# A change to a kernel

A Trainium2 kernel in raw Bass. Each change is traced through the code before it is run; then its result is given, and at the end why.

## The inputs

From the reference program:

~~~python
kernel_name = 'mk_decoder_postln_d1_seqx_r4_ec7d72'
~~~

The reference program's inputs, by name, type and shape:

~~~text
x: float32 [16, 256, 512]
ctx_2048: float32 [16, 256, 512]
L0_attn_Wq: float32 [512, 512]
L0_attn_bq: float32 [512]
L0_attn_Bq: float32 [16, 512]
L0_attn_Aq: float32 [512, 16]
L0_attn_Wk: float32 [512, 512]
L0_attn_bk: float32 [512]
L0_attn_Bk: float32 [16, 512]
L0_attn_Ak: float32 [512, 16]
L0_attn_Wv: float32 [512, 512]
L0_attn_bv: float32 [512]
L0_attn_Bv: float32 [16, 512]
L0_attn_Av: float32 [512, 16]
L0_attn_Wo: float32 [512, 512]
L0_attn_bo: float32 [512]
L0_attn_Bo: float32 [16, 512]
L0_attn_Ao: float32 [512, 16]
L0_xattn_Wq: float32 [256, 256]
L0_xattn_bq: float32 [256]
L0_xattn_Wk: float32 [256, 256]
L0_xattn_bk: float32 [256]
L0_xattn_Wv: float32 [256, 256]
L0_xattn_bv: float32 [256]
L0_xattn_Wo: float32 [256, 256]
L0_xattn_bo: float32 [256]
L0_ffn_w_gating: float32 [2, 512, 2048]
L0_ffn_w_linear: float32 [2048, 512]
~~~

## The kernel

This version passes the check below. Parts that the changes do not touch are left out, as marked.

~~~python
from contextlib import ExitStack
import concourse.bass as bass
from concourse import mybir
F32 = mybir.dt.float32
F32R = mybir.dt.float32r
BF16 = mybir.dt.bfloat16
FP8 = mybir.dt.float8e4
U16 = mybir.dt.uint16
U32 = mybir.dt.uint32
ALU = mybir.AluOpType
ACT = mybir.ActivationFunctionType
AX = mybir.AxisListType
P = 128
NB, L, D = 16, 256, 512
PAIRS = NB // 2
COLS = 2 * L
# ... lines 17 to 20 left out
DC = D // P
SG = P // SDH
PROBS = 5
XH, XK = 16, 16
X_SCALE = XK ** -0.5
CC = L // P
XG = P // XK
TT = D // P
# ... lines 29 to 35 left out
class Waits:
    def __init__(self, engine):
        self.engine, self.seen = engine, {}
    def wait_ge(self, sem, n):
        if n > self.seen.get(id(sem), 0):
            self.engine.wait_ge(sem, n)
            self.seen[id(sem)] = n
class Region:
    def __init__(self, nc, offset, size):
        self.nc, self.at, self.end = nc, offset, offset + size
    def sb(self, name, shape, dt):
        size = {F32: 4, F32R: 4, BF16: 2, FP8: 1}[dt]
        for n in shape[1:]:
            size *= n
        t = self.nc.alloc_sbuf_tensor_at(name, shape, dt, offset=self.at)
        self.at += -(-size // 32) * 32
        assert self.at <= self.end, (name, self.at, self.end)
        return t
class Sems:
    def __init__(self, nc, ctx, tag):
        self.nc, self.ctx, self.tag = nc, ctx, tag
    def sem(self, name):
        return self.ctx.enter_context(self.nc.semaphore(f"{self.tag}_{name}"))
# ... lines 59 to 62 left out
def self_attention_phase(nc, ctx, mem, banks, shared, a, x1_dram, f, wg_dram, wo_dram, sums_dram,
# ... lines 64 to 81 left out
    prob = r.sb("sa_prob", [P, PROBS, 2, L], F32)
# ... lines 83 to 86 left out
    ol = r.sb("sa_ol", [P, COLS], F32R)
# ... lines 88 to 105 left out
    sums = r.sb("sa_sums", [P, 16], F32)
# ... lines 107 to 110 left out
    pj, mb, eb, od = banks[0:3], banks[3:5], banks[5:7], banks[7]
    U = PAIRS * SG
    S = 2 * SG
    STACK_AT = {"q": S, "k": S + 1}
    MAX_AT = 2 * S
    TURN_AT, EXP_AT = MAX_AT + SG, MAX_AT + S
    VALUES_AT = EXP_AT + SG + 1
# ... lines 118 to 122 left out
    at = {job: n for n, job in enumerate(order)}
    last_qkv = at["k", U - 1, 0]
    bank_of = [n % 3 if n <= last_qkv else n % 2 for n in range(len(order))]
    before = [max((m for m in range(n) if bank_of[m] == bank_of[n]), default=None)
# ... lines 127 to 142 left out
    s_e, s_exp, s_av, s_od = s.sem("e"), s.sem("exp"), s.sem("av"), s.sem("od")
    s_sums, s_inv, s_back, s_den = s.sem("sums"), s.sem("inv"), s.sem("back"), s.sem("den")
    s_norm, s_oh, s_ol = s.sem("norm"), s.sem("oh"), s.sem("ol")
# ... lines 146 to 156 left out
        i, left = divmod(slot - after - S - 4, 5)
        return i if left == 0 and 0 <= i < len(f_tiles) else None
    def unit(slot, at_slot, steps=S):
        u, n = divmod(slot - at_slot, S)
        return (u, n) if 0 <= u < U and n < steps else None
    def rows_half(slot, at_slot):
        n, left = divmod(slot - at_slot, S * SG)
        return n if left == 0 and 0 <= n < PAIRS else None
    def split_chunks(slot, at_slots):
        p, left = divmod(slot + S, S * SG)
# ... lines 167 to 180 left out
    def two(n):
# ... lines 182 to 186 left out
    def high_x(act, wait, p, c):
# ... lines 188 to 190 left out
        elif p:
            wait.wait_ge(s_pj, at["k", SG * p - 1, 0] + 1)
# ... lines 193 to 207 left out
    def sync(sp):
        wait = Waits(sp)
# ... lines 210 to 213 left out
        def stack(name, u):
# ... lines 215 to 217 left out
            dst, parts = (qst, "hlh") if name == "q" else (kst, "hhl")
# ... lines 219 to 222 left out
        for half in range(2):
            sp.dma_start(sums_dram[half], inv[1:9, :]).then_inc(s_zero, 16)
        sp.dma_start(ones_dram, kst[1][96:97].bitcast(F32)).then_inc(s_zero, 16)
        for slot in SLOTS:
# ... lines 227 to 254 left out
    def gpsimd(pool):
        wait = Waits(pool)
# ... lines 257 to 267 left out
        for slot in SLOTS:
# ... lines 269 to 294 left out
            for half in range(2):
                p = rows_half(slot, S * (SG - 1 + LATE) + 8 + half)
                if p is not None:
# ... lines 298 to 311 left out
                if p is not None:
# ... lines 313 to 317 left out
    def scalar(act):
        wait = Waits(act)
        wait.wait_ge(s_bias, 64)
        for c in range(DC):
            last = act.activation(raw[:, c * P:(c + 1) * P], bv[:, c:c + 1].broadcast_to([P, P]), ACT.Copy)
        last.then_inc(s_bvx, 1)
        wait.wait_ge(s_bo, 1)
        for slot in SLOTS:
            yield
            if (un := unit(slot, EXP_AT)):
# ... lines 328 to 330 left out
                wait.wait_ge(s_av, (e - PROBS) // 4 + 1)
                act.activation(prob[:, e % PROBS, :, :], eb[e % 2][:, :], ACT.Exp, scale=S_SCALE)\
                   .then_inc(s_exp, 1)
            if (un := unit(slot, TURN_AT + 1, 1)):
# ... lines 335 to 338 left out
            if (un := unit(slot, SUMS_AT, 1)):
# ... lines 340 to 342 left out
                act.dma_start(sums[:, :], sm[0::SDH, :, :].rearrange("j b (s n) -> j (b s) n", n=16))\
                   .then_inc(s_sums, 16)
            if (un := unit(slot, SUMS_AT + 3, 1)):
# ... lines 346 to 348 left out
                act.dma_start(inv[0::SDH, :].rearrange("j (s n) -> j s n", n=16), sums[:, :])\
                   .then_inc(s_back, 16)
            if (un := unit(slot, 2, 1)):
                u = un[0]
                wait.wait_ge(s_av, 2 * SG * (u // SG - 1))
                wait.wait_ge(s_pj, at["v", u, 0] + 1)
                act.activation(v[u // SG % 2][:, u % SG, :], pj[bank_of[at["v", u, 0]]][:, :], ACT.Copy)\
                   .then_inc(s_copied, 1)
            for m, name in enumerate("qk"):
                if (un := unit(slot, 4 + 2 * m, 1)):
                    u = un[0]
                    n = at[name, u, 0]
# ... lines 361 to 364 left out
            for b in range(2):
                if (un := unit(slot, VALUES_AT + SG * b + 1, 1)):
                    u = un[0]
                    wait.wait_ge(s_av, 2 * u + b + 1)
# ... lines 369 to 372 left out
            if (un := unit(slot, SUMS_AT + 7, 1)):
                u = un[0]
                wait.wait_ge(s_norm, u + 1)
                if u:
                    wait.wait_ge(s_pj, at["o", u - 1, 3] + 1)
                act.activation(oh[:, :], oc[:, u % 2].rearrange("p b n -> p (b n)"), ACT.Copy)\
                   .then_inc(s_oh, 1)
            for half in range(2):
                p = rows_half(slot, S * (SG - 1 + LATE) + 9 + half)
                if p is not None:
                    n = 2 * p + half
                    wait.wait_ge(s_nm, n + 1)
                    for t in (0, 1):
                        x, one = xnat[:, 2 * (n % 4) + t, :], slice(2 * half + t, 2 * half + t + 1)
                        act.activation(x, x, ACT.Identity, bias=rstd[:, 2, one], scale=rstd[:, 1, one])\
# ... lines 388 to 390 left out
    def tensor(pe):
        wait = Waits(pe)
        def bank_free(n):
            if before[n] is not None:
                left(wait, before[n])
        def project_chunk(name, u, c):
            n, p = at[name, u, 0], u // SG
# ... lines 398 to 407 left out
            last = split3(pe, pj[bank_of[n]][:, :], lhs, rhs, c == 0, c == DC - 1)
            if c == DC - 1:
                last.then_inc(s_pj, 1)
            elif name == "k" and u % SG == SG - 1:
                last.then_inc(s_xfree, 1)
        def project_out(u, t):
            n, cols = at["o", u, t], slice(t * P, (t + 1) * P)
# ... lines 415 to 417 left out
            split3(pe, pj[bank_of[n]][:, :], [o[:, cols] for o in (oh, ol)],
                   [w["o"][:, u % SG, :] for w in (wh, wl)], True, True).then_inc(s_pj, 1)
        def values(u, b):
            wait.wait_ge(s_exp, S * u + SG * (b + 1))
            wait.wait_ge(s_od, 2 * u + b)
            wait.wait_ge(s_copied, 3 * (u // SG * SG + 2 * b + 1) + 1)
            for of_ones in (False, True):
                for t in range(2):
                    for j in range(SG):
                        h = (u % SG) * SG + j
                        lhs = ones[:, :] if of_ones else \
                            v[(u // SG) % 2][:, 2 * b + t, h * SDH:(h + 1) * SDH]
                        last = pe.matmul(od[32 * j:32 * j + 32, of_ones * L:(of_ones + 1) * L], lhs,
                                         prob[:, (S * u + SG * b + j) % PROBS, t, :],
                                         start=(t == 0), stop=(t == 1))
            last.then_inc(s_av, 1)
        wait.wait_ge(s_bvx, 1)
        for c in range(DC):
            last = pe.matmul(pj[0][:, :], raw[:, c * P:(c + 1) * P], prob_2k[:, c, :],
                             start=(c == 0), stop=(c == DC - 1))
        last.then_inc(s_bo, 1)
        wait.wait_ge(s_bob, 1)
        for slot in SLOTS:
            yield
            for b in range(2):
                if (un := unit(slot, VALUES_AT + SG * b, 1)):
                    values(un[0], b)
            if (un := unit(slot, EXP_AT)):
# ... lines 446 to 449 left out
                wait.wait_ge(s_exp, e - 1)
                for t in range(2):
                    last = pe.matmul(eb[e % 2][:, t * L:(t + 1) * L],
                                     k[0:97, j, b * L + t * P:b * L + (t + 1) * P],
                                     q[0:97, j, b * L:(b + 1) * L], start=True, stop=True)
                last.then_inc(s_e, 1)
            if (un := unit(slot, MAX_AT, SG)):
                u, step = un
                for n in (2 * step, 2 * step + 1):
# ... lines 459 to 462 left out
                    for t in range(2):
                        last = pe.matmul(mb[m % 2][:, t * L:(t + 1) * L],
                                         q[0:96, j, b * L + t * P:b * L + (t + 1) * P],
                                         k[0:96, j, b * L:(b + 1) * L], start=True, stop=True)
                    last.then_inc(s_mb, 1)
            if (un := unit(slot, TURN_AT, 1)):
# ... lines 469 to 474 left out
            if step < 6 and u < U:
# ... lines 476 to 479 left out
    def vector(dve):
        wait = Waits(dve)
# ... lines 482 to 485 left out
        for slot in SLOTS:
            yield
            if (un := unit(slot, MAX_AT, SG)):
# ... lines 489 to 495 left out
            if (un := unit(slot, TURN_AT, 1)):
# ... lines 497 to 501 left out
            for w, t in out_tiles(slot, 1):
                m, n = 2 * (w // SG) + t // 2, at["o", w, t]
# ... lines 504 to 515 left out
            if (un := unit(slot, SUMS_AT + 2, 1)):
                u = un[0]
                wait.wait_ge(s_sums, 16 * (u + 1))
                dve.reciprocal(sums[:, :], sums[:, :]).then_inc(s_inv, 1)
            if (un := unit(slot, SUMS_AT + 5, 1)):
# ... lines 521 to 526 left out
            if i is not None:
# ... lines 528 to 534 left out
            if i is not None:
# ... lines 536 to 538 left out
    class Left:
        def projections(wait):
            wait.wait_ge(s_pj, last_qkv + 1)
        def parts(wait):
            wait.wait_ge(s_st[(U - 1) % 3], 96 * ((U - 1) // 3 + 1))
            wait.wait_ge(s_pl, 2 * U)
        def stacks(wait, n):
            wait.wait_ge(s_e, S * (max(range(n, U, 3)) + 1))
        def values(wait):
            wait.wait_ge(s_av, 2 * U)
        def output(wait):
            wait.wait_ge(s_pj, len(order))
# ... lines 551 to 555 left out
        def bank(wait, n):
            if n < 3:
                left(wait, last_of_bank[n])
            elif n == 7:
                wait.wait_ge(s_od, 2 * U)
            elif n < 5:
                wait.wait_ge(s_mfree, len(m_order))
            elif n < 7:
                wait.wait_ge(s_exp, S * U)
# ... lines 565 to 570 left out
def merge_lora(nc, s, a, names, wh, wl, raw, lora_raw, lora, banks, load_xraw, high_x, low_x):
# ... lines 572 to 588 left out
    with nc.Block() as block:
        @block.sync
        def _(sp):
# ... lines 592 to 596 left out
            for n, name in enumerate(names):
# ... lines 598 to 604 left out
        def _(pe):
            for n in range(4):
                pe.wait_ge(s_rest["b"], n + 1)
                pe.wait_ge(s_rest["a"], n + 1)
                for c in range(DC):
                    if n:
                        pe.wait_ge(s_sum, DC * (n - 1) + c + 1)
                    pe.matmul(banks[c][:, :], lora["b"][0:3 * BLOCK, n, c * P:(c + 1) * P],
                              lora["a"][0:3 * BLOCK, n, :], start=True, stop=True).then_inc(s_pr, 1)
        @block.vector
        def _(dve):
# ... lines 616 to 618 left out
            for n, name in enumerate(names):
                dve.wait_ge(s_w[n], 16)
                for c in range(DC):
                    dve.wait_ge(s_pr, DC * n + c + 1)
                    w = raw[n][:, c, :]
                    dve.scalar_tensor_tensor(w, banks[c][:, :], LORA_SCALE, w, ALU.mult, ALU.add)\
# ... lines 625 to 641 left out
        def _(act):
# ... lines 643 to 647 left out
            for n, name in enumerate(names):
# ... lines 649 to 651 left out
                if n == 0:
                    for c in range(DC):
# ... lines 654 to 660 stand in the diff
    s = Sems(nc, ctx, "xa")
    names = ["q", "k", "v", "o"]
    groups = XH // XG
    ident, mhalf = shared["ident"], shared["mhalf"]
    r = mem("projections")
    wh = {n: r.sb(f"xa_w{n}h", [P, CC, L], F32R) for n in "qkv"}
    wl = {n: r.sb(f"xa_w{n}l", [P, CC, L], F32R) for n in "qkv"}
    xh, xl, ch, cl = (r.sb("xa_" + n, [P, CC, D], F32R) for n in ["xh", "xl", "ch", "cl"])
    craw = r.sb("xa_craw", [P, CC, D], F32)
# ... lines 670 to 672 left out
    wh["o"], wl["o"] = r.sb("xa_woh", [P, CC, L], F32R), r.sb("xa_wol", [P, CC, L], F32R)
    x1 = [r.sb(f"xa_x1_{n}", [P, CC, D], F32) for n in range(4)]
    wraw = mem("weights")
    wraw = {n: wraw.sb(f"xa_wraw_{n}", [P, CC, L], F32) for n in names}
    qst = [mem("weights").sb("xa_qst0", [P, XG // 2, D], F32R)]
    r = mem("stacks")
    for n in (1, 2):
        kst.append(r.sb(f"xa_kst{n}", [P, XG // 2, D], F32R))
        qst.append(r.sb(f"xa_qst{n}", [P, XG // 2, D], F32R))
# ... lines 682 to 692 stand in the diff
    bv = r.sb("xa_bv", [P, CC], F32)
    mneg = r.sb("xa_mneg", [P, 2, 32], F32)
    mrow = r.sb("xa_mrow", [32, 2, P], F32R)
    sums = r.sb("xa_sums", [P, SPREAD], F32)
    stats = r.sb("xa_stats", [P, CC, 6], F32)
    mv = r.sb("xa_mv", [P, CC, 2], F32)
    rstd = r.sb("xa_rstd", [P, 3, CC], F32)
    pj, ob = banks[2], banks[7]
# ... lines 701 to 739 stand in the diff
    s_ones, s_krow = [s.sem("ones0"), s.sem("ones1")], [s.sem(f"krow{n}") for n in range(3)]
    s_bo, s_boe = s.sem("bo"), s.sem("boe")
# ... lines 742 to 749 left out
    s_e, s_exp, s_av = s.sem("e"), s.sem("exp"), s.sem("av")
    s_oc = [s.sem("oc0"), s.sem("oc1")]
    s_sums, s_inv, s_back = s.sem("sums"), s.sem("inv"), s.sem("back")
    s_den = [s.sem("den0"), s.sem("den1")]
    s_o, s_of, s_oh, s_ol = s.sem("o"), s.sem("of"), s.sem("oh"), s.sem("ol")
# ... lines 755 to 758 left out
    def unit(slot, at_slot, steps=S):
        u, n = divmod(slot - at_slot, S)
        return (u, n) if 0 <= u < U and n < steps else None
    def output_half(slot, after):
        halves, left = divmod(slot - OUT_AT - after, S // 2)
        return divmod(halves, 2) if left == 0 and 0 <= halves < 2 * U else None
    def batch(slot, at_slot):
        b, left = divmod(slot - at_slot, BATCH)
        return b if left == 0 and 0 <= b < NB else None
# ... lines 768 to 772 left out
        for half in range(2):
# ... lines 774 to 782 left out
    def high_x(act, wait, b):
        wait.wait_ge(s_x1[b % 4], 16 * (b // 4 + 1))
        if b:
            wait.wait_ge(s_pj, at["q", 2 * b - 1] + 1)
        act.activation(xh[:, :, :], x1[b % 4][:, :, :], ACT.Copy).then_inc(s_hi, 1)
    def high_c(act, wait, b):
        wait.wait_ge(s_c, 16 * (b + 1))
        if b:
            wait.wait_ge(s_pj, at["v", b - 1, 1] + 1)
# ... lines 792 to 800 left out
    def sync(sp):
        wait = Waits(sp)
# ... lines 803 to 805 left out
        def stack(name, u):
# ... lines 807 to 811 left out
            elif u < 3:
                left.stacks(wait, (2, 0)[u - 1])
            dst, order = (qst, (0, 1, 0)) if name == "q" else (kst, (0, 0, 1))
            for r, m in enumerate(order):
# ... lines 816 to 836 left out
        for slot in SLOTS:
# ... lines 838 to 842 left out
            if (un := unit(slot, TURN_AT + 1, 1)):
# ... lines 844 to 850 left out
            if (un := output_half(slot, 1)):
                u, half = un
                wait.wait_ge(s_oc[half], u + 1)
# ... lines 854 to 866 stand in the diff
                (left.rounding, left.values)[half](wait)
                spread = inv_dram[half].rearrange("j (o n) -> j o n", o=1).broadcast_to([8, XK, D])
                sp.dma_start(den[half][:, :], spread).then_inc(s_den[half], 16)
            if (un := unit(slot, STACK_AT, 1)):
                stack("q", un[0])
            if (un := unit(slot, STACK_AT + 5, 1)):
                stack("k", un[0])
            if (b := batch(slot, -40)):
# ... lines 875 to 881 stand in the diff
                    sp.dma_start(rows(x2_dram, b)[:, t, :], x1[b % 4][:, t, :]).then_inc(s_out[b % 4], 16)
            for q in range(2):
                if slot == BATCH * (4 + q):
# ... lines 885 to 887 left out
            if slot == BATCH * 6:
                wait.wait_ge(s_out[0], 32)
                wait.wait_ge(s_out[1], 32)
                left.output(wait)
# ... lines 892 to 894 left out
    def gpsimd(pool):
        wait = Waits(pool)
# ... lines 897 to 901 left out
        yield
        low_c(pool, wait, 0)
# ... lines 904 to 910 stand in the diff
                    wait.wait_ge(s_pjfree, at[job] + 1)
                    if u:
                        wait.wait_ge(s_st[(u - 1) % 3], 192 * ((u - 1) // 3 + 1))
                    pool.tensor_copy(part[name][:, 0, :], raw[name][:, :]).then_inc(s_ph, 1)
# ... lines 915 to 921 stand in the diff
                    wait.wait_ge(s_ol, u)
# ... lines 923 to 933 stand in the diff
                pool.tensor_tensor(ol[:, u // 2 % 2, u % 2], of[:, :],
                                   oh[:, u // 2 % 2, u % 2].bitcast(F32), ALU.subtract)\
# ... lines 936 to 944 stand in the diff
                    wait.wait_ge(s_mv, n + 1)
                    pool.tensor_scalar(rstd[:, 0, one], mv[:, one, 1], EPS, None, ALU.add)\
# ... lines 947 to 956 left out
    def scalar(act):
        wait = Waits(act)
# ... lines 959 to 975 left out
        for t in range(CC):
# ... lines 977 to 980 left out
        for slot in SLOTS:
            yield
            if (un := unit(slot, EXP_AT)):
# ... lines 984 to 1003 stand in the diff
                    m, g = "qk".index(name), u % 2
                    wait.wait_ge(s_pj, n + 1)
                    wait.wait_ge(s_pl, 2 * u + m - 1)
                    act.activation(raw[name][:, :], pj[:, :], ACT.Identity, bias=bqk[:, m, g:g + 1])\
# ... lines 1008 to 1014 stand in the diff
                        left.parts(wait)
                    wait.wait_ge(s_pj, n + 1)
                    for half in range(2):
                        last = act.activation(
# ... lines 1019 to 1032 stand in the diff
                    wait.wait_ge(s_nm, CC * b + t + 1)
                    act.activation(x, x, ACT.Identity, bias=rstd[:, 2, one], scale=rstd[:, 1, one])\
# ... lines 1035 to 1041 stand in the diff
        def project_part(job, i):
            name, n = job[0], at[job]
            if name in "qk":
                b, g = divmod(job[1], 2)
                terms = [(slice(0, D), i, [w[name][:, i, g * P:(g + 1) * P] for w in (wh, wl)],
                          [x[:, i, :] for x in ((xh, xl) if name == "q" else (ch, cl))])]
            elif name == "v":
                b, c0 = job[1], (2 * job[2] + i) * P
                terms = [(slice(i * L, (i + 1) * L), c, [x[:, c, c0:c0 + P] for x in (ch, cl)],
                          [w[name][:, c, :] for w in (wh, wl)]) for c in range(CC)]
            else:
                b, t = job[1], job[2]
                terms = [(slice(0, D), i, [w[name][:, i, t * P:(t + 1) * P] for w in (wh, wl)],
                          [o[:, b % 2, i, :] for o in (oh, ol)])]
            if name == "o":
                wait.wait_ge(s_oh, groups * b + i + 1)
                wait.wait_ge(s_ol, groups * b + i + 1)
            else:
                wait.wait_ge(s_hi, 2 * b + (1 if name == "q" else 2))
                wait.wait_ge(s_low, 2 * b + (1 if name == "q" else 2))
            if i == 0:
                wait.wait_ge(s_boe, CC)
                wait.wait_ge(s_wl, names.index(name) + 1)
                wait.wait_ge(s_pjfree, n)
            for cols, c, lhs, rhs in terms:
                last = split3(pe, pj[:, cols], lhs, rhs, c == 0, c == CC - 1)
            if i == 1:
                last.then_inc(s_pj, 1)
        def mb_free(m):
            if mb_before[m] is None:
# ... lines 1072 to 1090 stand in the diff
        yield
        yield
        yield
# ... lines 1094 to 1096 left out
        for t in range(CC):
            for c in range(CC):
                last = pe.matmul(pj[:, t:t + 1], wraw["o"][:, c, t * P:(t + 1) * P], bv[:, c:c + 1],
                                 start=(c == 0), stop=(c == CC - 1))
        last.then_inc(s_bo, 1)
        for slot in SLOTS:
            yield
            if (un := unit(slot, EXP_AT)):
# ... lines 1105 to 1111 left out
                if eb_before[e] is None:
                    left.bank(wait, eb[e])
                else:
                    wait.wait_ge(s_exp, eb_before[e] + 1)
                pe.matmul(banks[eb[e]][:, :], kst[u % 3][rows_of, head // 2, t * P:(t + 1) * P],
                          qst[u % 3][rows_of, head // 2, :], start=True, stop=True).then_inc(s_e, 1)
            if (un := unit(slot, MAX_AT)):
                u, n = un
                m, t = m_at[un], n // 2 % TT
                rows_of = slice((n + 1) % 2 * 64, (n + 1) % 2 * 64 + XROWS)
                wait.wait_ge(s_st[u % 3], 192 * (u // 3 + 1))
# ... lines 1123 to 1140 stand in the diff
            wait.wait_ge(s_wh, names.index(n) + 1)
            dve.tensor_tensor(wl[n][:, :, :], wraw[n][:, :, :], wh[n][:, :, :].bitcast(F32),
                              ALU.subtract).then_inc(s_wl, 1)
# ... lines 1144 to 1148 left out
        for slot in SLOTS:
            yield
            if (un := unit(slot, MAX_AT)):
# ... lines 1152 to 1154 left out
                column = (n + 1) % 2 * 16 + n // 8 * 4 + n // 2 % TT
                dve.tensor_reduce(mneg[:, u % 2, column:column + 1], banks[mb[m]][:, :], AX.X, ALU.max,
                                  negate=True).then_inc(s_mfree, 1)
            if slot == 20:
                left.parts(wait)
# ... lines 1160 to 1163 left out
            if (un := unit(slot, TURN_AT, 1)):
                u = un[0]
                m = m_at[u, "turn"]
# ... lines 1167 to 1173 stand in the diff
                    x = x1[b % 4]
                    wait.wait_ge(s_boe, CC)
# ... lines 1176 to 1178 left out
                    wait.wait_ge(s_pjfree, n + 1)
                    dve.bn_stats(stats[:, t, :], x[:, t, :]).then_inc(s_bn, 1)
# ... lines 1181 to 1187 stand in the diff
    class Left:
        def projections(wait):
            wait.wait_ge(s_pj, max(at["q", U - 1], at["k", U - 1], at["v", NB - 1, 1]) + 1)
        def parts(wait):
            wait.wait_ge(s_st[(U - 1) % 3], 192 * ((U - 1) // 3 + 1))
            wait.wait_ge(s_pl, 2 * U)
# ... lines 1194 to 1202 stand in the diff
            elif n in mb:
                wait.wait_ge(s_mfree, len(m_order))
            elif n == 7:
                wait.wait_ge(s_oc[0], U)
                wait.wait_ge(s_oc[1], U)
            else:
                wait.wait_ge(s_exp, S * U)
# ... lines 1210 to 1213 left out
def ffn_phase(nc, ctx, mem, banks, shared, left, wg_dram, wo_dram, x2_dram, wg, s_wg, x2_first, s_first, out):
    s = Sems(nc, ctx, "ff")
    ident, mhalf = shared["ident"], shared["mhalf"]
    r = mem("projections")
    wg = wg + [r.sb(f"ff_wg{q}", [P, 2, DC, D], BF16) for q in range(len(wg), QUARTERS)]
    wo = r.sb("ff_wo", [P, HT, D], BF16)
    hq = [r.sb("ff_hq0", [P, HT, COLS], BF16)]
    gelu = r.sb("ff_gelu", [P, 4, COLS], BF16)
# ... lines 1222 to 1232 stand in the diff
    stats = r.sb("ff_stats", [P, 4, 6], F32)
    mv = r.sb("ff_mv", [P, 4, 2], F32)
    rstd = r.sb("ff_rstd", [P, 2, 4], F32)
    tb, gb, ub, lb = ([banks[n] for n in pair] for pair in [(3, 4), (1, 5), (6, 0), (7, 2)])
# ... lines 1237 to 1239 left out
    s_tb, s_x8, s_xq = s.sem("tb"), s.sem("x8"), s.sem("xq")
# ... lines 1241 to 1249 left out
        wait = Waits(sp)
# ... lines 1251 to 1280 left out
    def gpsimd(pool):
        wait = Waits(pool)
# ... lines 1283 to 1285 left out
        for p in range(PAIRS + 1):
            for h in range(HT):
                yield
                n = HT * p + h
                if p < PAIRS:
                    wait.wait_ge(s_hm, n + 1)
                    wait.wait_ge(s_hq, n - 3)
                    pool.tensor_tensor(total[:, n % 4, :], prod[:, n % 4, :], mag[:, n % 4, :],
# ... lines 1294 to 1303 left out
    def scalar(act):
        wait = Waits(act)
        def round_x(p, c):
# ... lines 1307 to 1309 left out
            act.activation(x8[:, c % 2, :], tb[c % 2][:, :], ACT.Copy, saturate=False)\
# ... lines 1311 to 1316 left out
            act.activation(xq[p % 2][:, c, :], x8[:, c % 2, :], ACT.Copy).then_inc(s_xq, 1)
        yield
        yield
        for c in range(DC):
            yield
            if c == 0:
                left.values(wait, 0)
# ... lines 1324 to 1337 left out
    def tensor(pe):
        wait = Waits(pe)
        def turn_x(p, c):
            wait.wait_ge(s_x2[p % 3], 16 * (p // 3 + 1))
            wait.wait_ge(s_x8, DC * p + c - 1)
            for t in range(4):
                last = pe.transpose(tb[c % 2][:, t * P:(t + 1) * P],
                                    x2[p % 3][:, t, c * P:(c + 1) * P], ident[:, :])
            last.then_inc(s_tb, 1)
        def down(p, t):
# ... lines 1348 to 1353 left out
            for h in range(HT):
                last = pe.matmul(lb[n % 2][:, :], hq[p % 2][:, h, t * P:(t + 1) * P],
                                 wo[:, h, :], start=(h == 0), stop=(h == HT - 1))
            last.then_inc(s_lb, 1)
# ... lines 1358 to 1364 left out
        for p in range(PAIRS + 1):
            for h in range(HT):
                yield
                n = HT * p + h
                if p < PAIRS:
# ... lines 1370 to 1372 left out
                    for k, banks, done, free in [(0, gb, s_gb, s_gelu), (1, ub, s_ub, s_prod)]:
# ... lines 1374 to 1376 left out
                        for c in range(DC):
                            last = pe.matmul(banks[n % 2][:, :],
                                             wg[q][:, k, c, h % 4 * P:(h % 4 + 1) * P],
                                             xq[p % 2][:, c, :],
                                             start=(c == 0), stop=(c == DC - 1))
                        last.then_inc(done, 1)
# ... lines 1383 to 1386 left out
    def vector(dve):
        wait = Waits(dve)
        def product(n):
# ... lines 1390 to 1396 left out
            dve.tensor_scalar(mag[:, n % 4, :].bitcast(U16), prod[:, n % 4, :].bitcast(U16),
                              EXPONENT_BF16, None, ALU.bitwise_and).then_inc(s_he, 1)
            wait.wait_ge(s_he, n + 1)
            dve.tensor_scalar(mag[:, n % 4, :], mag[:, n % 4, :], F8_SMALLEST, F8_ROUND,
                              ALU.max, ALU.mult).then_inc(s_hm, 1)
        def round_product(n):
# ... lines 1403 to 1405 left out
            dve.tensor_tensor(hq[n // HT % 2][:, n % HT, :], total[:, n % 4, :], mag[:, n % 4, :],
# ... lines 1407 to 1416 left out
        left.values(wait, 0)
        left.parts(wait)
        LAG = 2
        for p in range(PAIRS + 1):
            for h in range(HT):
# ... lines 1422 to 1439 left out
                elif p and p < PAIRS and h % 4 == 1 and h > 4:
# ... lines 1441 to 1448 left out
def kernel(**inputs):
# ... lines 1450 to 1467 left out
    a = {"x": give("x", x_in.reshape(-1, D)),
         "xT": give("xT", x_in.reshape(PAIRS, COLS, D).transpose(0, 2, 1))}
    lora_a = []
    for n in "qkvo":
# ... lines 1472 to 1478 left out
        lora_a.append(low)
# ... lines 1480 to 1493 left out
    out = nc.dram_tensor("out", (NB * L, D), F32, kind="ExternalOutput").ap()
    f = {"wg": give("wg", inputs["L0_ffn_w_gating"]), "wo": give("wo", inputs["L0_ffn_w_linear"])}
    build(nc, a, x, f, out)
# ... lines 1497 to 1503 stand in the diff
        turns.append(0)
        if CROSS_AT <= slot < CROSS_AT + CROSS_PRELUDE:
            turns.append(1)
        elif slot >= CROSS_SLOTS_AT:
            turns += [1] * (4 if slot < TAIL_AT else 3)
    for slot in range(turns.count(1) - CROSS_PRELUDE, steps[1] - CROSS_PRELUDE):
        beside = slot in FFN_AT or (slot > FFN_AT[-1] and (slot - FFN_AT[-1]) % 2 == 0)
        turns += [1] + [2] * beside
    return turns + [2] * (steps[2] - turns.count(2))
def build(nc, a, x, f, out):
    def scratch(name, shape, dt):
        return nc.dram_tensor(name, shape, dt, kind="Internal").ap()
    x1 = scratch("x1", (NB * L, D), F32)
    x2 = scratch("x2", (NB * L, D), F32)
    inv = scratch("inv", (2, 8, D), F32)
    one_row = scratch("one_row", (1, 4, COLS), F32)
    wg_rounded = scratch("wg_rounded", (QUARTERS, P, 2, DC, D), BF16)
    wo_rounded = scratch("wo_rounded", (P, HT, D), BF16)
    stretches, start = {}, 1152
    for name, size in [("projections", 73728), ("parts", 10240), ("stacks", 49152), ("values", 26624),
                       ("output", 20480), ("rows", 16384), ("rounding", 6144), ("sums", 12288),
                       ("weights", 8192), ("shared", 544), ("self_small", 1664), ("cross_small", 1664),
# ... lines 1526 to 1532 stand in the diff
        ctx.enter_context(nc.sbuf_tensor("arena", [P, (start - 1152) // 4], F32))
        banks = [ctx.enter_context(nc.psum_tensor(f"bank{n}", [P, 512], F32)) for n in range(8)]
        r = mem("shared")
        shared = {"ident": r.sb("ident", [P, P], F32), "mhalf": r.sb("mhalf", [P, 4], F32)}
        r = mem("rows")
        wg = [r.sb(f"wg{q}", [P, 2, DC, D], BF16) for q in range(2)]
        x2_first = mem("sums").sb("x2_first", [P, 4, D], F32)
        s = Sems(nc, ctx, "next")
        s_wg, s_first = [s.sem(f"wg{q}") for q in range(QUARTERS)], s.sem("x2_first")
        prelude, first, left, slots = self_attention_phase(
            nc, ctx, mem, banks, shared, a, x1, f, wg_rounded, wo_rounded, inv, one_row)
        then, left, more = cross_attention_phase(
            nc, ctx, mem, banks, shared, left, x, x1, x2, inv, one_row, wg_rounded, wg, s_wg, x2_first, s_first)
        last, rest = ffn_phase(
            nc, ctx, mem, banks, shared, left, wg_rounded, wo_rounded, x2, wg, s_wg, x2_first, s_first, out)
        turns = turns_of_phases([slots, more, rest])
        def program(name, engine):
            phases = [p[name](engine) for p in (first, then, last)]
# ... lines 1551 to 1571 left out
~~~

## The check

Each version is built for the chip and then run in the instruction-level simulator with its race detector on. The run must end, and the outputs must be finite and agree with the reference within bounds. A version can fail by a data race, a semaphore race, a deadlock, NaN or inf, wrong values, a read of memory that it has not written, or a refusal by the build. The simulator fills memory that was never written with NaN and refuses most reads of bytes that still belong to an earlier tile.

## Change 1, to the kernel above

~~~diff
--- before.py
+++ after.py
@@ -654,7 +654,7 @@
                         high_x(act, Waits(act), 0, c)
 XROWS = 3 * XK
 XTILES = XG * TT
-XPROBS = 12
+XPROBS = 12, 16
 SPREAD = D * 4 // P
 def cross_attention_phase(nc, ctx, mem, banks, shared, left, a, x1_dram, x2_dram, inv_dram, ones_dram, wg_dram,
                           wg, s_wg, x2_first, s_first):
@@ -682,11 +682,13 @@
     parts, values, rounding = mem("parts"), mem("values"), mem("rounding")
     v = [m.sb(f"xa_v{n}", [P, TT, 2, XH // 2, 2 * XK], F32) for n, m in enumerate([parts, r])]
     oh = r.sb("xa_oh", [P, 2, groups, D], F32R)
-    prob = values.sb("xa_prob", [P, XPROBS, D], F32)
+    prob = [values.sb(f"xa_prob{n}", [P, D], F32) for n in range(XPROBS[0])]
     oc = [rounding.sb(f"xa_oc{n}", [P, D], F32) for n in range(2)]
     den = [m.sb(f"xa_den{n}", [P, D], F32) for n, m in enumerate([rounding, values])]
     of = parts.sb("xa_of", [P, D], F32)
-    ol = mem("output").sb("xa_ol", [P, 2, groups, D], F32R)
+    output = mem("output")
+    ol = output.sb("xa_ol", [P, 2, groups, D], F32R)
+    prob += [output.sb(f"xa_prob{n}", [P, D], F32) for n in range(*XPROBS)]
     r = mem("cross_small")
     bqk = r.sb("xa_bqk", [P, 2, 2], F32)
     bo = r.sb("xa_bo", [P, CC], F32)
@@ -701,39 +703,38 @@
     U = NB * 2
     S = XTILES
     STACK_AT = 20
-    MAX_AT, TURN_AT, EXP_AT = S + 8, 2 * S + 10, 2 * S + 18
+    MAX_AT, TURN_AT, EXP_AT = S + 8, 2 * S + 10, 2 * S + 20
     BATCH = 2 * S
+    GROUP = 8
+    VALUES_AT = EXP_AT + GROUP + 2
     OUT_AT = EXP_AT + 19
     ONES_AT = 82
     PRELUDE = 5
-    part_slots = {}
+    slot_of = {}
     for u in range(U):
-        part_slots["q", u] = [S * u + 2, S * u + 6]
-        part_slots["k", u] = [S * u + 10, S * u + 14]
+        slot_of["q", u] = S * u + 2
+        slot_of["k", u] = S * u + 10
     for b in range(NB):
-        part_slots["v", b, 0] = [BATCH * b + 26, BATCH * b + 30]
-        part_slots["v", b, 1] = [BATCH * b + 50, BATCH * b + 54]
-        part_slots["o", b, 0] = [BATCH * (b + 2) + 58, BATCH * (b + 2) + 62]
-        part_slots["o", b, 1] = [BATCH * (b + 3) + 18, BATCH * (b + 3) + 22]
+        for t in range(CC):
+            slot_of["v", b, t] = BATCH * b + S * t + 26
+            slot_of["o", b, t] = BATCH * (b + 2) + S * t + 50
     for t in range(CC):
-        part_slots["o", NB - 1, t] = [BATCH * (NB + 1) + n for n in ((26, 58), (60, 62))[t]]
-    slot_of = {j: slots[-1] for j, slots in part_slots.items()}
+        slot_of["o", NB - 1, t] = BATCH * (NB + 1) + (58, 60)[t]
     at = {j: n for n, j in enumerate(sorted(slot_of, key=lambda j: slot_of[j]))}
-    parts_in, ends_in = {}, {}
-    for job in part_slots:
-        ends_in.setdefault(slot_of[job], []).append(job)
-        for i, slot in enumerate(part_slots[job]):
-            parts_in.setdefault(slot, []).append((job, i))
+    jobs_in = {}
+    for job in at:
+        jobs_in.setdefault(slot_of[job], []).append(job)
     m_order = [(S * u + MAX_AT + n, 0, (u, n)) for u in range(U) for n in range(S)]
     m_order += [(S * u + TURN_AT, 1, (u, "turn")) for u in range(U)]
     m_at = {job: n for n, (_, _, job) in enumerate(sorted(m_order, key=lambda m: m[:2]))}
-    def in_turn(count, two, three, begin):
-        at_bank = [two[n % 2] if n < begin else three[n % 3] for n in range(count)]
-        before = [max((m for m in range(max(0, n - 4), n) if at_bank[m] == at_bank[n]), default=None)
+    def in_turn(count, few, more, begin):
+        places = [few[n % len(few)] if n < begin else more[n % len(more)] for n in range(count)]
+        before = [max((m for m in range(max(0, n - 2 * len(more)), n) if places[m] == places[n]), default=None)
                   for n in range(count)]
-        return at_bank, before
+        return places, before
     mb, mb_before = in_turn(len(m_order), (3, 4), (3, 4, 1), (S + 1) * 4)
     eb, eb_before = in_turn(S * U, (5, 6), (5, 6, 0), S * 2)
+    place, prob_before = in_turn(S * U, *(range(n) for n in XPROBS), S * 2)
     SLOTS = range(max(slot_of.values()) + 12)
     s_w = {n: s.sem("w" + n) for n in names}
     s_bias, s_wh, s_wl = s.sem("bias"), s.sem("wh"), s.sem("wl")
@@ -854,13 +855,13 @@
                 wait.wait_ge(s_back, 16 * (2 * u + half))
                 sum_rows = oc[half][(1 - half) * XK::2 * XK, :].rearrange("j (s n) -> j s n", n=SPREAD)
                 sp.dma_start(sums[:, :], sum_rows).then_inc(s_sums, 16)
-            if (un := output_half(slot, 9)):
+            if (un := output_half(slot, 7)):
                 u, half = un
                 wait.wait_ge(s_inv, 2 * u + half + 1)
                 wait.wait_ge(s_den[half], 16 * u)
                 sp.dma_start(inv_dram[half][half::2, :].rearrange("j (s n) -> j s n", n=SPREAD),
                              sums[:, :]).then_inc(s_back, 16)
-            if (un := output_half(slot, 14)):
+            if (un := output_half(slot, 11)):
                 u, half = un
                 wait.wait_ge(s_back, 16 * (2 * u + half + 1))
                 wait.wait_ge(s_o, 2 * u + half - 1)
@@ -875,7 +876,7 @@
                 load_c(sp, wait, b)
             if (b := batch(slot, -27)):
                 load_x(sp, wait, b)
-            for job in ends_in.get(slot - 9, []):
+            for job in jobs_in.get(slot - 9, []):
                 if job[0] == "o":
                     _, b, t = job
                     wait.wait_ge(s_y, CC * b + t + 1)
@@ -904,7 +905,7 @@
         yield
         for slot in SLOTS:
             yield
-            for job in ends_in.get(slot - 2, []):
+            for job in jobs_in.get(slot - 2, []):
                 if job[0] in "qk":
                     name, u = job
                     n = 2 * u + "qk".index(name)
@@ -915,7 +916,7 @@
                     wait.wait_ge(s_ph, n + 1)
                     pool.tensor_tensor(part[name][:, 1, :], raw[name][:, :],
                                        part[name][:, 0, :].bitcast(F32), ALU.subtract).then_inc(s_pl, 1)
-            if (un := output_half(slot, 21)):
+            if (un := output_half(slot, 17)):
                 u, half = un
                 wait.wait_ge(s_den[half], 16 * (u + 1))
                 if half == 0:
@@ -923,11 +924,11 @@
                 left.parts(wait)
                 pool.tensor_tensor((of, oc[1])[half][:, :], oc[half][:, :], den[half][:, :], ALU.mult)\
                     .then_inc(s_o, 1)
-            if (un := unit(slot, OUT_AT + 39, 1)):
+            if (un := unit(slot, OUT_AT + 35, 1)):
                 u = un[0]
                 wait.wait_ge(s_o, 2 * u + 2)
                 pool.tensor_tensor(of[:, :], of[:, :], oc[1][:, :], ALU.add).then_inc(s_of, 1)
-            if (un := unit(slot, OUT_AT + 43, 1)):
+            if (un := unit(slot, OUT_AT + 39, 1)):
                 u = un[0]
                 wait.wait_ge(s_oh, u + 1)
                 left.output(wait)
@@ -936,9 +937,9 @@
                     .then_inc(s_ol, 1)
             if (b := batch(slot, -17)):
                 low_x(pool, wait, b)
-            if (b := batch(slot, -8)):
+            if (b := batch(slot, -2)):
                 low_c(pool, wait, b)
-            for job in ends_in.get(slot - 3, []):
+            for job in jobs_in.get(slot - 3, []):
                 if job[0] == "o":
                     _, b, t = job
                     n, one = CC * b + t, slice(t, t + 1)
@@ -984,20 +985,24 @@
                 u, n = un
                 e = S * u + n
                 wait.wait_ge(s_e, e + 1)
-                wait.wait_ge(s_av, (e - XPROBS) // 4 + 1)
-                left.values(wait)
-                act.activation(prob[:, e % XPROBS, :], banks[eb[e]][:, :], ACT.Exp, scale=X_SCALE)\
+                if prob_before[e] is not None:
+                    wait.wait_ge(s_av, prob_before[e] // GROUP + 1)
+                elif place[e] < XPROBS[0]:
+                    left.values(wait)
+                else:
+                    left.output(wait)
+                act.activation(prob[place[e]][:, :], banks[eb[e]][:, :], ACT.Exp, scale=X_SCALE)\
                    .then_inc(s_exp, 1)
             if (un := output_half(slot, 0)):
                 u, half = un
-                wait.wait_ge(s_av, S // 4 * u + 4 * half + 4)
+                wait.wait_ge(s_av, S // GROUP * u + 2 * half + 2)
                 if half == 0:
                     wait.wait_ge(s_o, 2 * u - 1)
                 else:
                     wait.wait_ge(s_of, u)
                 left.rounding(wait)
                 act.activation(oc[half][:, :], ob[:, :], ACT.Copy).then_inc(s_oc[half], 1)
-            for job in ends_in.get(slot - 1, []):
+            for job in jobs_in.get(slot - 1, []):
                 n = at[job]
                 if job[0] in "qk":
                     name, u = job
@@ -1008,7 +1013,7 @@
                        .then_inc(s_pjfree, 1)
                 elif job[0] == "v":
                     _, b, t = job
-                    wait.wait_ge(s_av, S // 4 * 2 * (b - 1))
+                    wait.wait_ge(s_av, S // GROUP * 2 * (b - 1))
                     if b % 2:
                         left.stacks(wait, 1)
                     else:
@@ -1019,14 +1024,14 @@
                             v[b % 2][:, 2 * t:2 * t + 2, half, :, half * XK:(half + 1) * XK],
                             columns(pj[:, :])[:, :, half], ACT.Copy)
                     last.then_inc(s_pjfree, 1)
-            if (un := unit(slot, OUT_AT + 41, 1)):
+            if (un := unit(slot, OUT_AT + 37, 1)):
                 u = un[0]
                 wait.wait_ge(s_of, u + 1)
                 left.stacks(wait, 1)
                 if u >= 4:
                     wait.wait_ge(s_pj, at["o", u // 2 - 2, CC - 1] + 1)
                 act.activation(oh[:, u // 2 % 2, u % 2], of[:, :], ACT.Copy).then_inc(s_oh, 1)
-            for job in ends_in.get(slot - 6, []):
+            for job in jobs_in.get(slot - 6, []):
                 if job[0] == "o":
                     _, b, t = job
                     one, x = slice(t, t + 1), x1[b % 4][:, t, :]
@@ -1035,7 +1040,7 @@
                        .then_inc(s_y, 1)
             if (b := batch(slot, -18)):
                 high_x(act, wait, b)
-            if (b := batch(slot, -9)):
+            if (b := batch(slot, -3)):
                 high_c(act, wait, b)
     def tensor(pe):
         wait = Waits(pe)
@@ -1072,19 +1077,20 @@
                 left.bank(wait, mb[m])
             else:
                 wait.wait_ge(s_mfree, mb_before[m] + 1)
-        def values(u, quad):
-            half, t = quad // 4, quad % 4
-            wait.wait_ge(s_exp, S * u + 4 * quad + 4)
+        def values(u, group):
+            half, t0 = group // 2, group % 2 * 2
+            wait.wait_ge(s_exp, S * u + GROUP * (group + 1))
             wait.wait_ge(s_pjfree, at["v", u // 2, 1] + 1)
             wait.wait_ge(s_ones[u // 2 % 2], 2)
-            if t == 0:
+            if t0 == 0:
                 wait.wait_ge(s_oc[1 - half], u + half)
                 left.bank(wait, 7)
-            for j in range(4):
-                last = pe.matmul(ob[32 * j:32 * j + 32, :],
-                                 v[(u // 2) % 2][:, t, half, 4 * (u % 2) + j, :],
-                                 prob[:, (S * u + 4 * quad + j) % XPROBS, :],
-                                 start=(t == 0), stop=(t == TT - 1))
+            for t in (t0, t0 + 1):
+                for j in range(4):
+                    last = pe.matmul(ob[32 * j:32 * j + 32, :],
+                                     v[(u // 2) % 2][:, t, half, 4 * (u % 2) + j, :],
+                                     prob[place[S * u + 16 * half + 4 * t + j]][:, :],
+                                     start=(t == 0), stop=(t == TT - 1))
             last.then_inc(s_av, 1)
         yield
         yield
@@ -1123,18 +1129,17 @@
                 mb_free(m)
                 pe.matmul(banks[mb[m]][:, :], qst[u % 3][rows_of, n // 8, t * P:(t + 1) * P],
                           kst[u % 3][rows_of, n // 8, :], start=True, stop=True).then_inc(s_mb, 1)
-            if (un := unit(slot, EXP_AT + 34, 1)):
-                values(un[0], 7)
-            if (un := unit(slot, EXP_AT + 6, S - 7)) and un[1] % 4 == 0:
-                values(un[0], un[1] // 4)
+            if (un := unit(slot, VALUES_AT)) and un[1] % GROUP == 0:
+                values(un[0], un[1] // GROUP)
             if (un := unit(slot, TURN_AT, 1)):
                 u = un[0]
                 m = m_at[u, "turn"]
                 mb_free(m)
                 wait.wait_ge(s_mfree, m_at[u, S - 1] + 1)
                 pe.transpose(banks[mb[m]][0:32, 0:P], mneg[:, u % 2, :], ident[:, :]).then_inc(s_mb, 1)
-            for job, i in parts_in.get(slot, []):
-                project_part(job, i)
+            for job in jobs_in.get(slot, []):
+                for i in range(2):
+                    project_part(job, i)
     def vector(dve):
         wait = Waits(dve)
         def low_w(n):
@@ -1167,7 +1172,7 @@
                 wait.wait_ge(s_mb, m + 1)
                 wait.wait_ge(s_row[u % 2], 32 * (u // 2))
                 dve.tensor_copy(mrow[:, u % 2, :], banks[mb[m]][0:32, 0:P]).then_inc(s_mfree, 1)
-            for job in ends_in.get(slot - 1, []):
+            for job in jobs_in.get(slot - 1, []):
                 if job[0] == "o":
                     n = at[job]
                     _, b, t = job
@@ -1181,7 +1186,7 @@
                     wait.wait_ge(s_bn, CC * b + t + 1)
                     wait.wait_ge(s_nm, CC * b + t - 1)
                     dve.bn_aggr(mv[:, t, :], stats[:, t, :]).then_inc(s_mv, 1)
-            if (un := output_half(slot, 8)):
+            if (un := output_half(slot, 6)):
                 k = 2 * un[0] + un[1]
                 wait.wait_ge(s_sums, 16 * (k + 1))
                 dve.reciprocal(sums[:, :], sums[:, :]).then_inc(s_inv, 1)
@@ -1194,9 +1199,9 @@
         def stacks(wait, n):
             wait.wait_ge(s_e, S * (max(range(n, U, 3)) + 1))
         def values(wait, n):
-            wait.wait_ge(s_av, S // 4 * 2 * (max(range(n, NB, 2)) + 1))
+            wait.wait_ge(s_av, S // GROUP * 2 * (max(range(n, NB, 2)) + 1))
         def probabilities(wait):
-            wait.wait_ge(s_av, S // 4 * U)
+            wait.wait_ge(s_av, S // GROUP * U)
         def bank(wait, n):
             if n == 2:
                 wait.wait_ge(s_pjfree, len(at))
@@ -1222,11 +1227,11 @@
     r = mem("stacks")
     hq += [r.sb("ff_hq1", [P, HT, COLS], BF16)]
     x2 = [x2_first] + [r.sb(f"ff_x2_{n}", [P, 4, D], F32) for n in range(1, 3)]
-    x8 = mem("parts").sb("ff_x8", [P, 2, COLS], FP8)
-    r = mem("output_rest")
+    r = mem("parts")
+    x8 = r.sb("ff_x8", [P, 2, COLS], FP8)
     prod = r.sb("ff_prod", [P, 4, COLS], BF16)
-    mag = r.sb("ff_mag", [P, 4, COLS], BF16)
-    xq = [m.sb(f"ff_xq{n}", [P, DC, COLS], BF16) for n, m in enumerate([r, mem("values")])]
+    mag = mem("output_rest").sb("ff_mag", [P, 4, COLS], BF16)
+    xq = [mem(where).sb(f"ff_xq{n}", [P, DC, COLS], BF16) for n, where in enumerate(["sums_rest", "values"])]
     total = mem("weights").sb("ff_total", [P, 4, COLS], F32)
     r = mem("ffn_small")
     warm = r.sb("ff_warm", [P, 4], F32)
@@ -1497,7 +1502,7 @@
     r = run_bass_kernel_spmd(nc, [arrays], core_ids=[0])
     return r.results[0]["out"].reshape(NB, L, D)
 CROSS_AT, CROSS_PRELUDE, CROSS_SLOTS_AT, TAIL_AT = 253, 5, 260, 281
-FFN_AT = [1022, 1046, 1070, 1078, 1086, 1094, 1106]
+FFN_AT = [1022, 1046, 1070, 1078, 1086, 1094, 1108]
 def turns_of_phases(steps):
     turns = []
     for slot in range(steps[0]):
@@ -1526,7 +1531,8 @@
                        ("ffn_small", 256)]:
         stretches[name] = start, size
         start += size
-    stretches["output_rest"] = stretches["output"][0] + 8192, 12288
+    stretches["output_rest"] = stretches["output"][0] + 16384, 4096
+    stretches["sums_rest"] = stretches["sums"][0] + 8192, 4096
     def mem(name):
         return Region(nc, *stretches[name])
     with ExitStack() as ctx:
~~~

### Trace

1. The hunks, in order.
   - `XPROBS = 12, 16`. `xa_prob` becomes twelve [P, D] tiles in `values` and four in `output`, behind `xa_ol`.
   - `EXP_AT` moves from 2S+18 to 2S+20. `GROUP = 8` and `VALUES_AT` are new. Each job has one slot in `slot_of`, and `jobs_in` replaces `parts_in`/`ends_in`.
   - `in_turn` is generalised and also gives `place`, `prob_before`.
   - The den, inv and output offsets become 7, 11, 17, 6, 35, 37, 39. `high_c`/`low_c` move to -3/-2.
   - `s_av` now counts groups of 8, in exp, oc, the v copies and `Left`.
   - `values` runs two t per group.
   - FFN: `prod` goes to `parts`, `mag` to `output_rest`, `xq0` to `sums_rest`. `FFN_AT` ends with 1108.

2. Space in bytes. `values` holds 12·2048 + 2048 (`den1`) = 26624 of 26624. `output` holds `ol` 8192 + 4·2048 = 16384 of 20480. `output_rest` starts at +16384 with 4096 and `mag` takes 4096. `parts` in the FFN takes 1024 + 4096 = 5120 of 10240. `sums_rest` is +8192 with 4096 and `xq0` takes 4096, ending at 12288 of 12288, behind `x2_first` at 0..8192. Everything fits.

3. Do `place` and `prob_before` protect reuse? With S=32, the first 64 use n%12, then n%16. e=12 has before 0. e=64 is place 0, and the newest earlier user is 60. e=67 has 63. e=68 is place 4 with 52, inside the window of 32. e=75 has 59. e=76..79 are places 12..15, before None, and take `left.output(wait)`. e=80 has 64. The act waits `prob_before // GROUP + 1`, exactly the group that reads the old tile, so no write comes early.

4. Can these waits deadlock? Exp e sits at slot 84+e, group k at 94+8k. In the 12-place part e=12+8k is at 96+8k against PE at 94+8k. In the 16-place part the pair is 100+8k against 94+8k. The switch is tighter: e=64 is at slot 148 and waits for `s_av` 8, which group 7 gives at PE slot 150. Before that PE issues e=64 (bank 6, before 63), e=65 (bank 0, `left.bank`) and e=66 (bank 5, before 62, `s_exp` 63). None needs exp 64. The MAX matmuls at 148..150 depend on the vector engine, whose next `output_half` step is 157. No job or turn lies there, and group 7 needs `s_exp` 64, reached at act slot 147. PE therefore gets to group 7, and act goes on.

5. Group accounting. Unit u runs groups at 94, 102, 110, 118 (+32u). The oc copies are at 103 and 119 and wait for 4u+2 and 4u+4. Group 2 waits for `s_oc[0]` u+1 (act 103), and the next unit's group 0 at 126 waits for `s_oc[1]` u+1 (act 119). The prob index 16·half+4t+j equals the old 4·quad+j. Each quadrant of `ob` sees start at t=0 and accumulates to t=3. By the Trainium skill's PSUM page, `first_mm` clears only the written quadrants, so the j groups do not disturb one another.

6. v copies. Act at 64b+27 waits for 8(b-1) groups; the last is unit 2b-3 group 3 at PE slot 64b+22. Values for unit 2b at 94+64b wait for `at["v", u // 2, 1]`, from slot 64b+58.

7. Job slots modulo 64 are q 2/34, k 10/42, v 26/58, o 50/18, all distinct. The last two are 1146 and 1148. Both parts run back to back, with i=0 start and i=1 stop. For v, each column half finishes before the next half's start. `s_pjfree` n orders bank 2.

8. Inputs. `high_c` at 64b-3 waits for v(b-1,1), PE slot 64b-6; `low_c` follows at 64b-2; k(2b) comes at 64b+10. `high_x` at 64b-18 follows q(2b-1) at 64b-30. Part reuse on pool at 32u+4 needs the stacks of u-1, issued by 32u-7. Is the later EXP too late for stack reuse? Stack u is at 32u+20, and the last exp matmul of u-3 is at 32u+19, which PE issues without needing that stack. The exact wait in `stack` is left out.

9. Output chain. Per unit: sums 104, reciprocal 109, inv 110, den 114, multiply 120, second multiply 136, add 138, oh 140, ol 142. The next unit's `of` write at 152 waits for `s_ol`; its oc copies at 135 and 151 wait for `s_o` and `s_of`, from 120 and 138. o(b,0) at 64b+178 follows ol of 2b+1 at 64b+174. oh for b at 64b+140 waits for o(b-2,1) at 64b+82. No cycle arises.

10. Hand-over from self-attention. Cross slot k≥84 follows self slot 281+(k-84)//3. Act's first exp at 84 follows self slot 281, where the last self values run. `left.output` on pool at 142 follows self slot 300 instead of 301; on act slot 160 it follows 306. `SUMS_AT` of the self phase is left out, but its last value copy is near 282 and `oh` comes seven slots after SUMS_AT, near 290. Act and pool therefore appear to have issued what the last projection needs. The old `sa_ol` bytes are read by PE, which `s_pj` of `len(order)` covers; the other tenants are not printed.

11. FFN overlays. `prod` at 0..4096 behind `x8` lies over `xa_v0` (8192 bytes), not over `of`. Vector waits `left.values(wait, 0)`, now 4·2·15 = 120, the last group of unit 29, before its loop; act has the same wait before `x8`. `mag` sits where `xq0` was, and no printed cross tile uses those bytes. `xq0` is in `sums_rest`: do old self readers remain? The sums lead through inv, den and oh/ol to PE's last self projections, long before group 120 on PE. `xq1` lies over prob 0 and 1; `probabilities` asks for 128, the right total, though its calling line is left out.

12. FFN timing. The last exp is at 84+1023 = 1107, and the last entry of `FFN_AT` is 1108, as 1106 followed 1105. The last group is at 1110, as 1108 before, so its distance to the FFN turns is unchanged. The last job is 1148 instead of 1150, and the act turn with `left.values` (1070) follows group 120 at 1046.

13. Names. `range(*XPROBS)` gives 12..15; the unpacked ranges fit `few, more, begin`. The wider window in `in_turn` still takes the newest user, so banks 3, 4, 1 and 5, 6, 0 stay guarded. No printed line uses `ends_in`, `part_slots` or the old integer `XPROBS`.

14. Weighing. No fault was found. The riskiest new access is the exp write at e=64, when the ring grows from 12 to 16; `wait.wait_ge(s_av, prob_before[e] // GROUP + 1)` closes it, and step 4 shows it can be met. What remains is the unprinted self tail and FFN waits. The forecast is a pass.

Verdict before the run: it passes the check (chance of passing: 84 in 100).

### Result

The version passed the check. It also gave the right result on a Trainium2 chip.

## Why change 1 passed

A near version deadlocked:

~~~text
DeadlockException: Deadlock detected!
simulate(): machine quiescent with 61 timeline(s) still parked — deadlock:
  core 0 I-1040: parked on SemWait { wait: SyncWait { sync_type: semaphore, id: 198, ant_name: Some("xa_inv"), wait_mode: sem_ge_imm, wait_value: Some(2), wait_reg: None }, receive_overhead_ns: 0 }
  core 0 I-14146: parked on SemWait { wait: SyncWait { sync_type: semaphore, id: 193, ant_name: Some("xa_exp"), wait_mode: sem_ge_imm, wait_value: Some(37), wait_reg: None }, receive_overhead_ns: 29 }
~~~

From that version to this one:

~~~diff
--- before.py
+++ after.py
@@ -938,5 +938,5 @@
             if (b := batch(slot, -17)):
                 low_x(pool, wait, b)
-            if (b := batch(slot, -8)):
+            if (b := batch(slot, -2)):
                 low_c(pool, wait, b)
             for job in jobs_in.get(slot - 3, []):
@@ -1041,5 +1041,5 @@
             if (b := batch(slot, -18)):
                 high_x(act, wait, b)
-            if (b := batch(slot, -9)):
+            if (b := batch(slot, -3)):
                 high_c(act, wait, b)
     def tensor(pe):
~~~

The place that could break most easily is the context load. `slot_of["v", b, t] = BATCH * b + S * t + 26` puts job v(b-1,1) at slot 64b-6. `high_c` waits for it with `wait.wait_ge(s_pj, at["v", b - 1, 1] + 1)`. In the kernel before the change the job's last part was at 64b-10, and `batch(slot, -9)` came one slot later.

The near version kept -9. For b=2 the scalar engine stops at slot 119 until the projection of slot 122 is done. It has issued exponentials only up to e=35. At slot 122 the tensor engine reaches the score matmul e=38 before the job. Its bank was last used by e=36, so it waits for `s_exp` 37, which the scalar engine would give at slot 120. The message shows exactly that: `xa_exp`, `wait_value: Some(37)`. The parked `xa_inv` wait for 2 is likely a consequence: the reciprocal is at vector slot 125, behind maxima that need the stopped tensor engine.

`batch(slot, -3)` puts `high_c` at 125, after slot 122, when e=41 is already issued. `low_c` follows at 126, and k(4) reads the parts at 138. The rule comes from the code: each engine's program runs in slot order, and a wait must not point at work that itself needs the waiter's later slots.

The trace in hindsight. The deciding step is 8: it places `high_c` at 64b-3 after the job at 64b-6, but does not test the exponentials that the tensor engine needs before that job, where the near version's cycle lies. Step 12 is false in "its distance to the FFN turns is unchanged": this holds for turn 1108 and those after it, while 1094 and the five listed before it stay, so 1094 is now 16 slots before the last group, not 14. Step 11 is false in "`prod` at 0..4096 behind `x8`": `x8` takes bytes 0..1024 of `parts`, so `prod` is at 1024..5120; that still lies inside the 8192 bytes of `xa_v0`, so its conclusion holds. Step 14 names e=64 as the riskiest access; the closure in step 4 recounts correctly, but the evidence points to the context load. Step 10 rests on left-out lines (the values of `SG` and `SUMS_AT`), and steps 8 and 11 leave part of the stack and FFN waits open. The pass settles these doubts for the simulator; the given chip result was right too.

To carry over. When a change moves a projection job to a later slot, recount every wait on its completion in another engine's slot program, and check that the producer can reach the job using only increments the waiter has already issued, bank reuse included.
